# A change to a kernel

A Trainium2 kernel in Tile for eight cores. Each change is traced through the code before it is run; then its result is given, and at the end why.

## The inputs

From the reference program:

~~~python
kernel_name = 'mk_flamingo_gated_d1_seqx_r2_539c44'
~~~

The reference program's inputs, by name, type and shape, before any split over the cores:

~~~text
x: bfloat16 [16, 256, 2048]
ctx_4096: bfloat16 [16, 256, 2048]
g_xattn: bfloat16 [1]
g_ffn: bfloat16 [1]
L0_xattn_Wq: bfloat16 [256, 256]
L0_xattn_bq: bfloat16 [256]
L0_xattn_Wk: bfloat16 [256, 256]
L0_xattn_bk: bfloat16 [256]
L0_xattn_Wv: bfloat16 [256, 256]
L0_xattn_bv: bfloat16 [256]
L0_xattn_Wo: bfloat16 [256, 256]
L0_xattn_bo: bfloat16 [256]
L0_ffn_router_weight: bfloat16 [64, 2048]
L0_ffn_router_bias: bfloat16 [64]
L0_ffn_expert_bias: bfloat16 [64, 2048]
~~~

## The kernel

This version passes the check below.

~~~python
from itertools import chain, islice
from concourse import mybir
import concourse.bass as bass
import concourse.tile as tile
from concourse.libnrt import logical_to_physical_core_id
from concourse.masks import make_identity
from concourse.replica_groups import CoreAddress, get_dma_mask_from_physical
BF = mybir.dt.bfloat16
F32 = mybir.dt.float32
ENG = mybir.EngineType
ALU = mybir.AluOpType
ACT = mybir.ActivationFunctionType
C, T, E, NU = 256, 2048, 64, 4
TH = T // 2
HD = 32
QW, KW = 47, 64
NW = 22
NP = NW // 2
GRP = ((0, 4), (4, 4), (8, 3))
NG = len(GRP)
PADK = QW * (NW - 1) + KW
PADQ = QW * NW
CW = 1060
PADF = T + 15
EPS = 1e-5
DOWN = 2.0 ** -27
CHUNKS = ((0, 512), (512, 1024), (1024, PADK))
def input_shard_spec():
    return {}
def target(arm, rank):
    n4 = int(arm) // 128
    base = arm.logical - arm.logical % 8
    p = logical_to_physical_core_id(base + rank, n4)
    t = CoreAddress.from_physical(p)
    return t.pnc, t.rid, get_dma_mask_from_physical(int(arm) % 128, p)
def kernel(tc, ins, outs):
    nc = tc.nc
    out = outs[0]
    x_d, c_d = ins["x"], ins["ctx_4096"]
    rw_d, eb_d = ins["L0_ffn_router_weight"], ins["L0_ffn_expert_bias"]
    wd = {k: ins["L0_xattn_W" + k] for k in "qkvo"}
    bd = {k: ins["L0_xattn_b" + k] for k in "qkvo"}
    const = tc.alloc_tile_pool(name="const", bufs=1)
    work = tc.alloc_tile_pool(name="work", bufs=1)
    psum = tc.alloc_tile_pool(name="psum", bufs=1, space=bass.MemoryType.PSUM)
    def g_bank(shape, dt=F32):
        return psum.tile(shape, dt, name="g", bufs=6)
    NS = 2 * NU
    land, bigs = [], []
    for s in range(NS):
        if s < NS // 2:
            land.append([nc.dram_tensor(f"land{s}_{q}", (128, 2, TH), BF, kind="Internal")[:, :, :] for q in range(4)])
        else:
            big = const.tile([128, 3, 2, TH + 2], BF, name=f"land{s}")
            own = const.tile([128, 1, TH + 2], BF, name=f"land{s}_0")
            land.append([own[:]] + [big[:, q] for q in range(3)])
            bigs.append(big)
            last_big, last_own = big, own
    nc.vector.memset(last_big[:, :, :, TH:TH + 2], 0.0)
    nc.vector.memset(last_own[:, :, TH:TH + 2], 0.0)
    ident = const.tile([128, 128], BF, name="ident")
    make_identity(nc, ident[:])
    xall = const.tile([128, NU, 2, TH + 2], BF, name="xall")
    call = const.tile([128, NU, 2, CW], BF, name="call")
    xs = [xall[:, u] for u in range(NU)]
    cs = [call[:, u] for u in range(NU)]
    nc.vector.memset(call[:, :, :, 0:16], 0.0)
    nc.vector.memset(call[:, :, :, 1040:CW], 0.0)
    sumw = const.tile([128, 2, E], F32, name="sumw")
    kps = [const.tile([128, 2, PADK + 1], BF, name=f"kp{u}") for u in range(NU)]
    vps = [const.tile([128, NP, C], BF, name=f"vp{u}") for u in range(NU)]
    qps = [const.tile([128, 2, PADQ], BF, name=f"qp{u}") for u in range(NU)]
    s1 = const.tile([128, 2, NU, 2, 2], F32, name="s1")
    ex = [const.tile([128, 2, 2, E + 2], F32, name=f"ex{u}") for u in range(NU)]
    rows = const.tile([128, 2, NU, 2, 2], F32, name="rows")
    wraw = {k: const.tile([128, 2, C], BF, name="wraw" + k) for k in "kvqo"}
    def load_w(eng, k):
        eng.dma_start(out=wraw[k][:], in_=wd[k][:, :].rearrange("(t p) c -> p t c", p=128))
    pid = nc.sync.partition_id()
    b0 = (pid // 2) * 4
    hf = pid % 2
    def load_x(u):
        nc.sync.dma_start(out=xs[u][:, :, 0:TH], in_=x_d[bass.ds(b0 + u, 1), :, bass.ds(hf * TH, TH)].rearrange("o (t p) c -> p (o t) c", p=128))
    def load_c(u):
        nc.sync.dma_start(out=cs[u][:, :, bass.ds(16 - hf * 16, 1040)], in_=c_d[bass.ds(b0 + u, 1), :, bass.ds(hf * 1008, 1040)].rearrange("o (t p) c -> p (o t) c", p=128))
    warm = const.tile([1, 1], F32, name="warm")
    nc.vector.memset(warm[:], 0.0)
    brow = {k: const.tile([2, 128], BF, name="brow" + k) for k in "qkvo"}
    gg = const.tile([128, 2], BF, name="gg")
    bvr = const.tile([1, C], BF, name="bvr")
    rw = const.tile([E, TH], BF, name="rw")
    eb = const.tile([E + 1, TH], BF, name="eb")
    def load_b(eng, k):
        eng.dma_start(out=brow[k][:], in_=bd[k][:].rearrange("(t p) -> t p", p=128))
    load_b(nc.scalar, "k")
    load_w(nc.scalar, "k")
    load_x(0)
    load_c(0)
    xother = qps[NU - 1][:, :, 0:TH]
    nc.sync.dma_start(out=xother, in_=x_d[bass.ds(b0, 1), :, bass.ds(TH - hf * TH, TH)].rearrange("o (t p) c -> p (o t) c", p=128))
    load_w(nc.sync, "q")
    load_w(nc.sync, "v")
    nc.scalar.activation(warm[:], warm[:], ACT.Exp)
    for k in "qvo":
        load_b(nc.gpsimd, k)
    load_c(1)
    load_x(1)
    load_w(nc.sync, "o")
    nc.sync.dma_start(out=rw[:], in_=rw_d[:, bass.ds(hf * TH, TH)])
    load_x(2)
    load_x(3)
    load_c(2)
    load_c(3)
    nc.sync.dma_start(out=eb[0:E, :], in_=eb_d[:, bass.ds(hf * TH, TH)])
    nc.gpsimd.dma_start(out=bvr[:], in_=bd["v"][:].unsqueeze(0))
    nc.gpsimd.dma_start(out=gg[:, 0:1], in_=ins["g_xattn"][:].partition_broadcast(128))
    nc.gpsimd.dma_start(out=gg[:, 1:2], in_=ins["g_ffn"][:].partition_broadcast(128))
    rbb = const.tile([128, E], BF, name="rbb")
    nc.gpsimd.dma_start(out=rbb[:], in_=ins["L0_ffn_router_bias"][:].partition_broadcast(128))
    hv = const.tile([128, 2], F32, name="hv")
    for arm in tc.SwitchCoreId([ENG.Pool], n=256):
        nc.gpsimd.memset(hv[:, 0:1], float(arm.logical % 2))
        nc.gpsimd.memset(hv[:, 1:2], float(1 - arm.logical % 2))
    band = const.tile([128, 8, QW], BF, name="band")
    nc.gpsimd.memset(band[:], 0.0)
    for g in range(2):
        sl = band[g * KW:(g + 1) * KW]
        nc.gpsimd.affine_select(out=sl, in_=sl, pattern=[[0, 8], [-1, QW]], base=0, channel_multiplier=1, compare_op=ALU.is_ge, fill=-1e30)
        nc.gpsimd.affine_select(out=sl, in_=sl, pattern=[[0, 8], [1, QW]], base=15, channel_multiplier=-1, compare_op=ALU.is_ge, fill=-1e30)
    sel = const.tile([128, 9, 32], BF, name="sel")
    nc.vector.memset(sel[:], 0.0)
    nc.vector.memset(sel[:].rearrange("p a b -> p (a b)")[:, 0:8 * 33:33], DOWN)
    nc.vector.memset(sel[:, 8, 0:1], DOWN)
    nc.vector.memset(sel[:, 8, 8:32], DOWN)
    nc.vector.memset(sel[:, 0, 6:32], DOWN)
    rsel = const.tile([128, 8, 4, 32], BF, name="rsel")
    nc.gpsimd.memset(rsel[:], 0.0)
    nc.gpsimd.affine_select(out=rsel[:], in_=rsel[:], pattern=[[-1, 8], [-32, 4], [0, 32]], base=0, channel_multiplier=1, compare_op=ALU.not_equal, fill=1.0)
    onef = const.tile([128, 128], BF, name="onef")
    nc.vector.memset(onef[:], 1.0)
    mhalf = const.tile([128, 8], F32, name="mhalf")
    nc.vector.memset(mhalf[:], -0.5)
    padi = const.tile([1, 2, KW], BF, name="padi")
    nc.vector.memset(padi[:], 0.0)
    nc.vector.memset(padi[:, 0, 0:8], 1.0)
    nc.vector.memset(padi[:, 1, 8 + TH - QW * (NW - 1):KW], 1.0)
    nc.vector.tensor_scalar(out=padi[:, 0, :], in0=padi[:, 0, :], scalar1=hv[0:1, 1:2], scalar2=None, op0=ALU.mult)
    nc.vector.tensor_scalar(out=padi[:, 1, :], in0=padi[:, 1, :], scalar1=hv[0:1, 0:1], scalar2=None, op0=ALU.mult)
    consts = []
    wT = {}
    def transpose_w(k):
        ps = g_bank([128, 2, C], BF)
        for ot in range(2):
            for ct in range(2):
                nc.tensor.transpose(ps[:, ct, ot * 128:(ot + 1) * 128], wraw[k][:, ot, ct * 128:(ct + 1) * 128], ident[:])
        return ps
    def weight(k):
        ps = transpose_w(k)
        wT[k] = const.tile([128, 2, C], BF, name="wT" + k)
        nc.scalar.copy(wT[k][:], ps[:])
    bcol = const.tile([128, 4, 2], BF, name="bcol")
    bias = const.tile([128, 4, 2], F32, name="bias")
    def bias_columns(ks):
        ps = g_bank([128, 4, 2], BF)
        for i, k in enumerate("qkvo"):
            if k in ks:
                nc.tensor.transpose(ps[:, i, :], brow[k][:], ident[0:2, 0:2])
                nc.scalar.copy(bcol[:, i, :], ps[:, i, :])
                nc.scalar.copy(bias[:, i, :], ps[:, i, :])
    nbv = const.tile([1, C], BF, name="nbv")
    tg = const.tile([128, 2], F32, name="tg")
    tgd = const.tile([128, 1], F32, name="tgd")
    def late_consts():
        nc.vector.memset(eb[E:E + 1, :], 1.0)
        nc.scalar.activation(tg[:], gg[:], ACT.Tanh)
        nc.vector.tensor_scalar(out=tgd[:], in0=tg[:, 0:1], scalar1=DOWN, scalar2=None, op0=ALU.mult)
        ps = transpose_w("o")
        wT["o"] = const.tile([128, 2, C], BF, name="wTo")
        nc.vector.tensor_scalar(out=wT["o"][:], in0=ps[:], scalar1=tgd[:], scalar2=None, op0=ALU.mult)
        yield "c"
        ps = g_bank([128, 2])
        for ot in range(2):
            for ct in range(2):
                nc.tensor.matmul(ps[:, ot:ot + 1], lhsT=wT["o"][:, ct, ot * 128:(ot + 1) * 128], rhs=bcol[:, 2, ct:ct + 1], start=ct == 0, stop=ct == 1)
        bo2 = const.tile([128, 2], F32, name="bo2")
        nc.vector.tensor_scalar(out=bo2[:], in0=ps[:], scalar1=1.0 / DOWN, scalar2=None, op0=ALU.mult)
        nc.vector.scalar_tensor_tensor(out=bo2[:], in0=bias[:, 3, :], scalar=tg[:, 0:1], in1=bo2[:], op0=ALU.mult, op1=ALU.add)
        yield "c"
        wrT = const.tile([128, 8, E], BF, name="wrT")
        ps = g_bank([128, 8, E], BF)
        for j in range(8):
            nc.tensor.transpose(ps[:, j, :], rw[:, j * 128:(j + 1) * 128], ident[0:E, 0:E])
        nc.vector.tensor_copy(wrT[:], ps[:])
        yield "c"
        yield "c"
        ps = g_bank([128, E])
        for j in range(8):
            nc.tensor.matmul(ps[:], lhsT=onef[:], rhs=wrT[:, j, :], start=j == 0, stop=j == 7)
        nc.vector.tensor_copy(sumw[:, 0, :], ps[:])
        exchange(sumw[:, 1, :], sumw[:, 0, :], 37)
        consts.extend((bo2, wrT))
        yield "c"
    def gaps(n):
        for _ in range(n):
            yield "gap"
    def merge(mine, theirs, res, n, rs):
        d = work.tile([128, n], F32, name="mrg", bufs=2)
        tc.keep_in_program_order(nc.vector.tensor_tensor(out=d[:], in0=mine[:, :, 0], in1=theirs[:, :, 0], op=ALU.subtract))
        tc.keep_in_program_order(nc.vector.tensor_tensor(out=res, in0=mine, in1=theirs, op=ALU.add))
        nc.vector.tensor_tensor(out=d[:], in0=d[:], in1=d[:], op=ALU.mult)
        nc.vector.scalar_tensor_tensor(out=d[:], in0=d[:], scalar=EPS, in1=res[:, :, 1], op0=ALU.add, op1=ALU.add)
        nc.gpsimd.tensor_tensor(out=rs, in0=d[:], in1=mhalf[:, 0:n], op=ALU.pow)
    def half_stats(u):
        st = work.tile([128, 2, 2, 6], F32, name="st1", bufs=2)
        for ct in range(2):
            for j in range(2):
                i_ = nc.vector.bn_stats(out=st[:, ct, j, :], in_=xs[u][:, ct, j * 512:(j + 1) * 512])
                if ct + j == 0:
                    tc.keep_in_program_order(i_)
            nc.vector.bn_aggr(out=s1[:, 0, u, ct, :], in_=st[:, ct])
            if not ct:
                yield "s"
        nc.vector.tensor_scalar(out=s1[:, 0, u], in0=s1[:, 0, u], scalar1=0.5, scalar2=None, op0=ALU.mult)
    def flat(a):
        return a.rearrange("p u t k -> p (u t) k")
    def first_rows():
        st = work.tile([128, 2, 4, 6], F32, name="st0", bufs=1)
        mv = rows[:, 0, 0]
        for j in range(4):
            for ct in range(2):
                nc.vector.bn_stats(out=st[:, ct, j, :], in_=(xs[0], xother)[j // 2][:, ct, j % 2 * 512:(j % 2 + 1) * 512])
        for ct in range(2):
            nc.vector.bn_aggr(out=mv[:, ct, :], in_=st[:, ct])
        nc.vector.tensor_scalar(out=mv[:, :, 1], in0=mv[:, :, 1], scalar1=EPS, scalar2=None, op0=ALU.add)
        nc.gpsimd.tensor_tensor(out=mv[:, :, 1], in0=mv[:, :, 1], in1=mhalf[:, 0:2], op=ALU.pow)
    def other_rows():
        for u in range(1, NU):
            yield from half_stats(u)
            yield "s"
        exchange(s1[:, 1, 1:NU], s1[:, 0, 1:NU], 36)
        yield from gaps(4)
        r = flat(rows[:, 0, 1:NU])
        merge(flat(s1[:, 0, 1:NU]), flat(s1[:, 1, 1:NU]), r, 2 * (NU - 1), r[:, :, 1])
    def proj_k(u):
        ct_, kp = cs[u], kps[u]
        for c0, c1 in CHUNKS:
            for ot in range(2):
                ps = g_bank([128, 512])
                for ct in range(2):
                    nc.tensor.matmul(ps[:, 0:c1 - c0], lhsT=wT["k"][:, ct, ot * 128:(ot + 1) * 128], rhs=ct_[:, ct, 8 + c0:8 + c1], start=ct == 0, stop=ct == 1)
                nc.scalar.activation(kp[:, ot, c0:c1], ps[:, 0:c1 - c0], ACT.Identity, bias=bias[:, 1, ot:ot + 1])
                yield "k"
        nc.vector.tensor_scalar(out=kp[:, :, 0:8], in0=kp[:, :, 0:8], scalar1=hv[:, 0:1], scalar2=None, op0=ALU.mult)
        nc.vector.tensor_scalar(out=kp[:, :, 8 + TH:PADK], in0=kp[:, :, 8 + TH:PADK], scalar1=hv[:, 1:2], scalar2=None, op0=ALU.mult)
    def proj_v(u):
        ct_, vp = cs[u], vps[u]
        for i0 in range(0, NP, 2):
            if u and i0 == 2:
                mhl = q_scale(u)
            if u and i0 == 8:
                q_bias(u, mhl)
            n = min(2, NP - i0)
            ps = g_bank([128, 2, C])
            for i in range(n):
                p = i0 + i
                pad = {0: 0, NP - 1: 1}.get(p)
                for ct in range(2):
                    for g in range(2):
                        t0 = 8 + (2 * p + g) * QW
                        nc.tensor.matmul(ps[g * KW:(g + 1) * KW, i, :], lhsT=ct_[:, ct, t0:t0 + KW], rhs=wT["v"][:, ct, :], start=ct == 0, stop=ct == 1 and (pad is None or pad != g),
                                         tile_position=(0, g * KW))
                if pad is not None:
                    nc.tensor.matmul(ps[pad * KW:(pad + 1) * KW, i, :], lhsT=padi[:, pad, :], rhs=nbv[:], start=False, stop=True, tile_position=(0, pad * KW))
            (nc.vector.tensor_copy if i0 % 4 else nc.scalar.copy)(vp[:, i0:i0 + n, :], ps[:, 0:n, :])
            yield (u, "v", i0)
    wqss, qbs = {}, {}
    def q_scale(u):
        nc.gpsimd.memset(qps[u][:, :, TH:PADQ], 0.0)
        wqs = wqss[u] = work.tile([128, 2, C], BF, name="wqs", bufs=2)
        mhl = work.tile([128, 2, 2], BF, name="mhl", bufs=2)
        mean = rows[:, 0, u, :, 0]
        for ct in range(2):
            nc.vector.tensor_scalar(out=wqs[:, ct, :], in0=wT["q"][:, ct, :], scalar1=rows[:, 0, u, ct, 1:2], scalar2=None, op0=ALU.mult)
        nc.vector.tensor_copy(mhl[:, :, 0], mean)
        nc.vector.tensor_tensor(out=mhl[:, :, 1], in0=mean, in1=mhl[:, :, 0], op=ALU.subtract)
        return mhl
    def q_bias(u, mhl):
        qb = qbs[u] = work.tile([128, 2], F32, name="qb", bufs=2)
        ps = g_bank([128, 2, 2])
        for ot in range(2):
            for ct in range(2):
                nc.tensor.matmul(ps[:, ot, :], lhsT=wqss[u][:, ct, ot * 128:(ot + 1) * 128], rhs=mhl[:, ct, :], start=ct == 0, stop=ct == 1)
        nc.vector.tensor_tensor(out=qb[:], in0=bias[:, 0, :], in1=ps[:, :, 0], op=ALU.subtract)
        nc.vector.tensor_tensor(out=qb[:], in0=qb[:], in1=ps[:, :, 1], op=ALU.subtract)
    def proj_q(u):
        x_, qp, wqs, qb = xs[u], qps[u], wqss[u], qbs[u]
        for j in range(2):
            for ot in range(2):
                ps = g_bank([128, 512])
                for ct in range(2):
                    nc.tensor.matmul(ps[:], lhsT=wqs[:, ct, ot * 128:(ot + 1) * 128], rhs=x_[:, ct, j * 512:(j + 1) * 512], start=ct == 0, stop=ct == 1)
                nc.scalar.activation(qp[:, ot, j * 512:(j + 1) * 512], ps[:], ACT.Identity, bias=qb[:, ot:ot + 1])
                yield (u, "q", j, ot)
    def scores(b, k):
        kp, qp = kps[b], qps[b]
        p0, n_ = GRP[k]
        n = n_ * QW
        S = [g_bank([128, 512]) for r in range(4)]
        for r in range(4):
            nc.tensor.matmul(S[r][:, 0:2 * n], lhsT=ident[:], rhs=band[:, 0:2 * n_].rearrange("p w q -> p (w q)"), start=True, stop=False, skip_group_check=True)
        for hh in range(2):
            for i in range(n_):
                for r in range(4):
                    for g in range(2):
                        w = 2 * (p0 + i) + g
                        nc.tensor.matmul(S[r][g * KW:(g + 1) * KW, hh * n + i * QW:hh * n + (i + 1) * QW], lhsT=kp[r * HD:(r + 1) * HD, hh, w * QW:w * QW + KW],
                                         rhs=qp[r * HD:(r + 1) * HD, hh, w * QW:(w + 1) * QW], start=False, stop=True, skip_group_check=True, tile_position=(r * HD, g * KW))
        P = []
        for r in range(4):
            p = work.tile([128, 2 * n], BF, name="p", bufs=8)
            nc.scalar.activation(p[:], S[r][:, 0:2 * n], ACT.Exp, scale=HD ** -0.5)
            P.append(p)
        return P
    def mix(b, k, P):
        vp, qp = vps[b], qps[b]
        p0, n_ = GRP[k]
        n = n_ * QW
        o = psum.tile([128, 1024], F32, name="o", bufs=1)
        d = o[:, 448:576].rearrange("p (g q) -> p g q", g=2)[:, :, 0:QW]
        for i in range(n_):
            for hh in range(2):
                for r in range(4):
                    h = 4 * hh + r
                    for g in range(2):
                        nc.tensor.matmul(o[r * HD:(r + 1) * HD, g * 576 + hh * n + i * QW:g * 576 + hh * n + (i + 1) * QW], lhsT=vp[g * KW:(g + 1) * KW, p0 + i, h * HD:(h + 1) * HD],
                                         rhs=P[r][g * KW:(g + 1) * KW, hh * n + i * QW:hh * n + (i + 1) * QW], start=True, stop=True, tile_position=(g * KW, r * HD))
        for m in range(2 * n_):
            for r in range(4):
                for g in range(2):
                    nc.tensor.matmul(d[r * HD:(r + 1) * HD, g, :], lhsT=sel[g * KW:(g + 1) * KW, 8 if m == 0 and n_ == 4 else m, :],
                                     rhs=P[r][g * KW:(g + 1) * KW, m * QW:(m + 1) * QW], start=m == 0, stop=m == 2 * n_ - 1, tile_position=(g * KW, r * HD))
        rec = work.tile([128, 2, QW], BF, name="rec", bufs=2)
        with nc.allow_low_precision(reason="the reciprocal is a bf16 matmul operand"):
            nc.vector.reciprocal(rec[:], d)
        t0, t1 = 2 * p0 * QW, 2 * (p0 + n_) * QW
        for g in range(2):
            dst = qp[:, :, t0:t1].rearrange("p h (i g q) -> p h g i q", g=2, q=QW)[:, :, g]
            nc.scalar.copy(dst, o[:, g * 576:g * 576 + 2 * n].rearrange("p (h i q) -> p h i q", h=2, q=QW))
        return rec
    def normalise(b, k, rec):
        qp = qps[b]
        p0, n_ = GRP[k]
        t0, t1 = 2 * p0 * QW, 2 * (p0 + n_) * QW
        for hh in range(2):
            rp = g_bank([128, 512])
            for i in range(n_):
                nc.tensor.matmul(rp[:, i * 2 * QW:(i + 1) * 2 * QW], lhsT=rsel[:, hh * n_ + i].rearrange("p r c -> p (r c)"), rhs=rec[:].rearrange("p g q -> p (g q)"), start=True, stop=True)
            nc.vector.tensor_tensor(out=qp[:, hh, t0:t1], in0=qp[:, hh, t0:t1], in1=rp[:, 0:t1 - t0], op=ALU.mult)
    x2Ts = [None] * NU
    def residual(u, bo_, wait):
        x_, ao = xs[u], qps[u]
        x2T = x2Ts[u] = work.tile([128, 8, C], BF, name="x2T", bufs=2)
        st = work.tile([128, 2, 2, 6], F32, name="st2", bufs=2)
        def flip(j):
            ps = g_bank([128, 4, C], BF)
            for i in range(4):
                for ot in range(2):
                    nc.tensor.transpose(ps[:, i, ot * 128:(ot + 1) * 128], x_[:, ot, (4 * j + i) * 128:(4 * j + i + 1) * 128], ident[:])
            nc.scalar.copy(x2T[:, 4 * j:4 * j + 4, :], ps[:])
        for j in range(2):
            for ot in range(2):
                ps = g_bank([128, 512])
                for ct in range(2):
                    nc.tensor.matmul(ps[:], lhsT=wT["o"][:, ct, ot * 128:(ot + 1) * 128], rhs=ao[:, ct, j * 512:(j + 1) * 512], start=ct == 0, stop=False)
                nc.tensor.matmul(ps[:], lhsT=ident[:], rhs=x_[:, ot, j * 512:(j + 1) * 512], start=False, stop=True)
                nc.scalar.activation(x_[:, ot, j * 512:(j + 1) * 512], ps[:], ACT.Identity, bias=bo_[:, ot:ot + 1])
                nc.vector.bn_stats(out=st[:, ot, j, :], in_=x_[:, ot, j * 512:(j + 1) * 512])
                yield (u, "o", j, ot)
            yield from gaps(wait)
            flip(j)
            yield (u, "t", j)
        mine = ex[u][:, 0]
        for ot in range(2):
            nc.vector.bn_aggr(out=mine[:, ot, 0:2], in_=st[:, ot])
        nc.vector.tensor_scalar(out=mine[:, :, 0:2], in0=mine[:, :, 0:2], scalar1=0.5, scalar2=None, op0=ALU.mult)
        nm = work.tile([128, 2], F32, name="nmh", bufs=2)
        nc.vector.tensor_scalar(out=nm[:], in0=mine[:, :, 0], scalar1=-1.0, scalar2=None, op0=ALU.mult)
        yield from gaps(wait + 1)
        ps = g_bank([128, 2, E])
        for ot in range(2):
            for j in range(8):
                nc.tensor.matmul(ps[:, ot, :], lhsT=x2T[:, j, ot * 128:(ot + 1) * 128], rhs=consts[1][:, j, :], start=j == 0, stop=j == 7)
        if u == 0:
            tc.keep_in_program_order(nc.vector.tensor_tensor(out=sumw[:, 0, :], in0=sumw[:, 0, :], in1=sumw[:, 1, :], op=ALU.add))
        for ot in range(2):
            nc.vector.scalar_tensor_tensor(out=mine[:, ot, 2:E + 2], in0=sumw[:, 0, :], scalar=nm[:, ot:ot + 1], in1=ps[:, ot, :], op0=ALU.mult, op1=ALU.add)
        if u < NU - 1:
            yield (u, "l")
        exchange(ex[u][:, 1], mine, 32 + u, land[2 * u - 1][1:] if u else ())
        if u:
            collect(u - 1, 1)
        yield "gap"
    gates = {}
    def route(u, wait):
        x_ = xs[u]
        mv = rows[:, 1, u]
        rs = work.tile([128, 2], F32, name="rs", bufs=2)
        merge(ex[u][:, 0, :, 0:2], ex[u][:, 1, :, 0:2], mv, 2, rs[:])
        nm = work.tile([128, 2], F32, name="nm", bufs=2)
        nc.vector.tensor_scalar(out=nm[:], in0=mv[:, :, 0], scalar1=-1.0, scalar2=None, op0=ALU.mult)
        raw = work.tile([128, 2, E], F32, name="raw", bufs=2)
        tc.keep_in_program_order(nc.vector.tensor_tensor(out=raw[:], in0=ex[u][:, 0, :, 2:E + 2], in1=ex[u][:, 1, :, 2:E + 2], op=ALU.add))
        if u == NU - 1:
            fsum = work.tile([128, 1], F32, name="fsum", bufs=1)
            means = work.tile([128, NU, 2], F32, name="means", bufs=1)
            nc.vector.tensor_copy(means[:], rows[:, 1, :, :, 0])
            nc.vector.reduce_sum(out=fsum[:], in_=means[:].rearrange("p u t -> p (u t)"), axis=mybir.AxisListType.X)
            nc.vector.tensor_scalar(out=x_[:, 1, TH:TH + 1], in0=fsum[:], scalar1=0.0, scalar2=None, op0=ALU.mult)
            nc.vector.tensor_scalar(out=x_[:, 1, TH + 1:TH + 2], in0=fsum[:], scalar1=0.0, scalar2=None, op0=ALU.mult)
        held = [experts(raw[:, ot, :], nm[:, ot:ot + 1], rs[:, ot:ot + 1]) for ot in range(2)]
        got = [next(held[ot]) for ot in range(2)]
        for _ in range(2):
            yield from gaps(wait)
            got = [next(held[ot]) for ot in range(2)]
        gates[u] = got
    def mix_out(u, wait):
        x_, got = xs[u], gates[u]
        mixed = [mixture(*got[ot]) for ot in range(2)]
        yield (u, "w")
        yield from gaps(wait)
        for ot in range(2):
            a, wdT = mixed[ot]
            for j in range(2):
                ps = g_bank([128, 512])
                nc.tensor.matmul(ps[:], lhsT=wdT[:], rhs=eb[:, j * 512:(j + 1) * 512], start=True, stop=True)
                sl = x_[:, ot, j * 512:(j + 1) * 512]
                nc.vector.scalar_tensor_tensor(out=sl, in0=sl, scalar=a, in1=ps[:], op0=ALU.mult, op1=ALU.add)
                yield (u, "e", ot, j)
                if ot and not j:
                    deliver(u, 0)
        yield from gaps(wait)
        deliver(u, 1)
    def mixture(cc_, wdn):
        ps = g_bank([E + 1, 128], BF)
        nc.tensor.transpose(ps[:], wdn[:], ident[:])
        wdT = work.tile([E + 1, 128], BF, name="wdT", bufs=2)
        nc.vector.tensor_copy(wdT[:], ps[:])
        return cc_[:, 2:3], wdT
    def experts(y, nm, r):
        l = work.tile([128, E], F32, name="l", bufs=2)
        yield
        first = nc.vector.scalar_tensor_tensor(out=l[:], in0=y, scalar=r, in1=rbb[:], op0=ALU.mult, op1=ALU.add)
        tc.keep_in_program_order(first)
        m8 = work.tile([128, 8], F32, name="m8", bufs=2)
        nc.vector.max(m8[:], l[:])
        nmx = work.tile([128, 1], F32, name="nmx", bufs=2)
        nc.vector.tensor_scalar(out=nmx[:], in0=m8[:, 0:1], scalar1=-1.0, scalar2=None, op0=ALU.mult)
        e = work.tile([128, E], F32, name="e", bufs=2)
        se = work.tile([128, 1], F32, name="se", bufs=2)
        nc.scalar.activation(e[:], l[:], ACT.Exp, bias=nmx[:], accum_out=se[:])
        lr = work.tile([128, E], F32, name="lr", bufs=2)
        nc.vector.match_replace(out=lr[:], in_to_replace=m8[:], in_values=l[:], imm_value=-3e38)
        yield
        sw = work.tile([128, 1], F32, name="sw", bufs=2)
        first = nc.vector.scalar_tensor_tensor(out=e[:], in0=lr[:], scalar=-2e38, in1=e[:], op0=ALU.is_le, op1=ALU.mult, accum_out=sw[:])
        tc.keep_in_program_order(first)
        wdn = work.tile([128, E + 1], BF, name="wdn", bufs=2)
        cc_ = work.tile([128, 4], F32, name="cc_", bufs=2)
        nc.vector.reciprocal(cc_[:, 0:1], se[:])
        nc.vector.tensor_scalar(out=wdn[:, 0:E], in0=e[:], scalar1=cc_[:, 0:1], scalar2=tg[:, 1:2], op0=ALU.mult, op1=ALU.mult)
        nc.vector.tensor_scalar(out=cc_[:, 1:2], in0=sw[:], scalar1=cc_[:, 0:1], scalar2=r, op0=ALU.mult, op1=ALU.mult)
        nc.vector.tensor_scalar(out=cc_[:, 2:3], in0=cc_[:, 1:2], scalar1=tg[:, 1:2], scalar2=1.0, op0=ALU.mult, op1=ALU.add)
        nc.vector.tensor_scalar(out=wdn[:, E:E + 1], in0=cc_[:, 1:2], scalar1=tg[:, 1:2], scalar2=nm, op0=ALU.mult, op1=ALU.mult)
        yield cc_, wdn
    shared = [l for ls in land for l in ls] + [e[:, 1] for e in ex] + [s1[:, 1], sumw[:, 1, :]]
    with tc.collective(replica_groups=[list(range(8))], shared_outs=shared, sems=38) as cc:
        def exchange(dst, src, sem, also=()):
            for arm in tc.SwitchCoreId([ENG.Pool], n=256):
                p, rid, mask = target(arm, arm.logical % 8 ^ 1)
                assert bin(mask).count("1") == 16
                cc.remote_dma(dst, src, remote_sem=cc.sems[sem], pid=p, routing_id=rid, dma_engine_mask=mask)
            cc.wait_inc(cc.sems[sem], 16, acquire=[dst, *also])
        def deliver(u, h):
            s = 2 * u + h
            r_ = slice(h * 128, (h + 1) * 128)
            w = land[s][0].shape[-1] if s == NS - 1 else TH
            for arm in tc.SwitchCoreId([ENG.Pool], n=256):
                rank = arm.logical % 8
                if rank:
                    p, rid, mask = target(arm, 0)
                    q = rank // 2
                    l = land[s][q]
                    cc.remote_dma(l[:, min(rank % 2, l.shape[1] - 1), 0:w], xs[u][:, h, 0:w], remote_sem=cc.sems[4 * s + q], pid=p, routing_id=rid, dma_engine_mask=mask)
            if not h or u == NU - 1:
                collect(u, h)
        def collect(u, h):
            s = 2 * u + h
            r_ = slice(h * 128, (h + 1) * 128)
            for arm in tc.SwitchCoreId([ENG.Pool, ENG.SP], n=256):
                rank = arm.logical % 8
                if rank == 0:
                    for q in range(1, 4):
                        cc.wait_inc(cc.sems[4 * s + q], 32 if q == 1 else 16, acquire=[land[s][q]])
                        nc.sync.dma_start(out=out[4 * q + u, r_, :].rearrange("p (a c) -> p a c", a=2), in_=land[s][q][:, :, 0:TH])
                    nc.sync.dma_start(out=out[u, r_, 0:TH], in_=xs[u][:, h, 0:TH])
                    for z in ([s] if u < NU - 1 else [s - 1, s] if h else []):
                        cc.wait_inc(cc.sems[4 * z], 16, acquire=[land[z][0]])
                        zr = slice(z % 2 * 128, (z % 2 + 1) * 128)
                        nc.sync.dma_start(out=out[u, zr, TH:T], in_=land[z][0][:, land[z][0].shape[1] - 1, 0:TH])
        done = set()
        def pull(gens, n=1, until=None):
            while gens and (n > 0 or (until is not None and until not in done)):
                try:
                    done.add(next(gens[0]))
                    n -= 1
                except StopIteration:
                    gens.pop(0)
        def weave(a, b):
            live = [a, b]
            while live:
                for g in list(live):
                    step = next(g, None)
                    if step is None:
                        live.remove(g)
                    else:
                        yield step
        def attention(fill, per, after):
            prev = None
            for i in range(NU * NG + 1):
                P = None
                if i < NU * NG:
                    u, k = divmod(i, NG)
                    need = (u, "q", min(1, (2 * sum(GRP[k]) * QW - 1) // 512), 1)
                    if need not in done:
                        pull(fill, 0, need)
                    P = scores(u, k)
                    pull(fill, per[0])
                if prev is not None:
                    u, k = divmod(i - 1, NG)
                    need = (u, "v", (sum(GRP[k]) - 1) // 2 * 2)
                    if need not in done:
                        pull(fill, 0, need)
                    rec = mix(u, k, prev)
                    pull(fill, per[1])
                    normalise(u, k, rec)
                    after(u, k)
                    pull(fill, per[2])
                prev = P
        fill = []
        last = []
        def after(u, k):
            if k == NG - 1 and u < NU - 1:
                bo2 = consts[0]
                res = residual(u, bo2, 0 if u + 2 < NU else 1)
                behind = chain(res, gaps(3), route(u, 1), gaps(5 if u + 2 < NU else 8), mix_out(u, 1))
                fill.append(weave(chain(proj_k(u + 2), proj_v(u + 2), proj_q(u + 2)), behind) if u + 2 < NU else behind)
            elif u == NU - 1:
                if k == 1:
                    last.append(residual(u, consts[0], 0))
                    pull(last, 2)
        with tc.manual_schedule(engines={ENG.PE}):
            with tc.high_priority():
                first_rows()
            weight("k")
            bias_columns("k")
            pull([proj_k(0)], 100)
            weight("q")
            bias_columns("qvo")
            weight("v")
            nc.vector.tensor_scalar(out=nbv[:], in0=bvr[:], scalar1=-1.0, scalar2=None, op0=ALU.mult)
            with tc.high_priority():
                mhl = q_scale(0)
            v0, q0 = [proj_v(0)], [proj_q(0)]
            pull(v0, 2)
            with tc.high_priority():
                q_bias(0, mhl)
            pull(q0, 2)
            fill += v0 + q0 + [weave(chain(proj_k(1), late_consts(), proj_v(1), proj_q(1)), other_rows())]
            attention(fill, (5, 4, 4), after)
            pull(fill, 200)
            pull(last, 100)
            pull([chain(route(NU - 1, 0), mix_out(NU - 1, 0))], 100)
    flags = const.tile([128, 8], F32, name="flags")
    nc.vector.tensor_copy(flags[:, 0:1], xs[-1][:, 1, TH:TH + 1])
    nc.vector.tensor_copy(flags[:, 1:2], last_own[:, 0, TH:TH + 1])
    nc.vector.tensor_copy(flags[:, 2:8].rearrange("p (q a) -> p q a", a=2), last_big[:, :, :, TH])
    fine = const.tile([128, 8], BF, name="fine")
    nc.vector.tensor_scalar(out=fine[:], in0=flags[:], scalar1=0.0, scalar2=None, op0=ALU.is_equal)
    ps = g_bank([1, 8])
    nc.tensor.matmul(ps[:], lhsT=onef[:, 0:1], rhs=fine[:], start=True, stop=True)
    nfine = const.tile([1, 1], F32, name="nfine")
    nc.vector.reduce_sum(out=nfine[:], in_=ps[:], axis=mybir.AxisListType.X)
    bad = const.tile([1, 1], mybir.dt.int32, name="bad")
    nc.vector.tensor_scalar(out=bad[:], in0=nfine[:], scalar1=-1.0, scalar2=8.0 * 128, op0=ALU.mult, op1=ALU.add)
    nbad = nc.values_load(bad[0:1, 0:1], min_val=0, max_val=8 * 128)
    def fp(a, n):
        return a[:, 0:2 * n].bitcast(F32)
    def safe_batch(i):
        xf = xall[:].rearrange("p u t c -> p (u t c)")
        cf = call[:].rearrange("p u t c -> p (u t c)")
        X = xf[:, 0:2 * T].rearrange("p (t c) -> p t c", t=2)
        AO = xf[:, 2 * T:4 * T].rearrange("p (t c) -> p t c", t=2)
        CT = cf[:, 0:2 * T].rearrange("p (t c) -> p t c", t=2)
        x2T = cf[:, 2 * T:4 * T].rearrange("p (j c) -> p j c", c=C)
        KF, QF, VF, tmp = (fp(l[:].rearrange("p q a c -> p (q a c)"), n) for l, n in zip(bigs, (PADF, PADF, PADF, 3072)))
        prod, mx, e, den, num, sc = (tmp[:, 512 * z:512 * (z + 1)] for z in range(6))
        for h in range(2):
            nc.sync.dma_start(out=X[:, h, 0:T], in_=x_d[bass.ds(i, 1), h * 128:(h + 1) * 128, :].rearrange("o p t -> (o p) t"))
            nc.sync.dma_start(out=CT[:, h, :], in_=c_d[bass.ds(i, 1), h * 128:(h + 1) * 128, :].rearrange("o p t -> (o p) t"))
        mv = work.tile([128, 2, 2], F32, name="mv1", bufs=2)
        def whole(src):
            r = work.tile([128, 2], F32, name="rS", bufs=2)
            for ct in range(2):
                st = work.tile([128, 4, 6], F32, name="stS", bufs=1)
                for j in range(4):
                    nc.vector.bn_stats(out=st[:, j, :], in_=src[:, ct, j * 512:(j + 1) * 512])
                nc.vector.bn_aggr(out=mv[:, ct, :], in_=st[:])
            nc.vector.tensor_scalar(out=r[:], in0=mv[:, :, 1], scalar1=EPS, scalar2=None, op0=ALU.add)
            nc.gpsimd.tensor_tensor(out=r[:], in0=r[:], in1=mhalf[:, 0:2], op=ALU.pow)
            return r
        r = whole(X)
        wq = fp(qps[0][:].rearrange("p t c -> p (t c)"), 512).rearrange("p (t c) -> p t c", t=2)
        whl = work.tile([128, 2, 2, C], BF, name="whl", bufs=1)
        mhl = work.tile([128, 2, 2], BF, name="mhl", bufs=2)
        for ct in range(2):
            nc.vector.tensor_scalar(out=wq[:, ct, :], in0=wT["q"][:, ct, :], scalar1=r[:, ct:ct + 1], scalar2=None, op0=ALU.mult)
        nc.vector.tensor_copy(whl[:, 0], wq)
        nc.vector.tensor_tensor(out=whl[:, 1], in0=wq, in1=whl[:, 0], op=ALU.subtract)
        nc.vector.tensor_copy(mhl[:, :, 0], mv[:, :, 0])
        nc.vector.tensor_tensor(out=mhl[:, :, 1], in0=mv[:, :, 0], in1=mhl[:, :, 0], op=ALU.subtract)
        for ot in range(2):
            o_ = slice(ot * 128, (ot + 1) * 128)
            ps = g_bank([128, 2])
            for ct in range(2):
                for z in range(2):
                    nc.tensor.matmul(ps[:], lhsT=whl[:, z, ct, o_], rhs=mhl[:, ct, :], start=ct + z == 0, stop=ct + z == 2)
            qb = work.tile([128, 2], F32, name="qb", bufs=2)
            nc.vector.tensor_tensor(out=qb[:, 0:1], in0=bias[:, 0, ot:ot + 1], in1=ps[:, 0:1], op=ALU.subtract)
            nc.vector.tensor_tensor(out=qb[:, 0:1], in0=qb[:, 0:1], in1=ps[:, 1:2], op=ALU.subtract)
            for buf in (KF, VF):
                nc.vector.memset(buf[:, 0:8], 0.0)
                nc.vector.memset(buf[:, 8 + T:PADF], 0.0)
            for j in range(4):
                t_ = slice(j * 512, (j + 1) * 512)
                for k, buf, bi in (("k", KF, 1), ("v", VF, 2)):
                    ps = g_bank([128, 512])
                    for ct in range(2):
                        nc.tensor.matmul(ps[:], lhsT=wT[k][:, ct, o_], rhs=CT[:, ct, j * 512:(j + 1) * 512], start=ct == 0, stop=ct == 1)
                    nc.scalar.activation(buf[:, 8 + j * 512:8 + (j + 1) * 512], ps[:], ACT.Identity, bias=bias[:, bi, ot:ot + 1])
                ps = g_bank([128, 512])
                for ct in range(2):
                    for z in range(2):
                        nc.tensor.matmul(ps[:], lhsT=whl[:, z, ct, o_], rhs=X[:, ct, t_], start=ct + z == 0, stop=ct + z == 2)
                nc.scalar.activation(QF[:, t_], ps[:], ACT.Identity, bias=qb[:, 0:1])
            def dots(j, w):
                ps = g_bank([128, 512])
                nc.vector.tensor_tensor(out=prod, in0=QF[:, j * 512:(j + 1) * 512], in1=KF[:, j * 512 + w:(j + 1) * 512 + w], op=ALU.mult)
                nc.tensor.matmul(ps[:], lhsT=heads[:], rhs=prod, start=True, stop=True)
                return ps
            for j in range(4):
                for w in range(16):
                    ps = dots(j, w)
                    if w == 0:
                        nc.vector.tensor_copy(mx, ps[:])
                    else:
                        nc.vector.tensor_tensor(out=mx, in0=ps[:], in1=mx, op=ALU.max)
                for w in range(16):
                    ps = dots(j, w)
                    nc.vector.tensor_tensor(out=sc, in0=ps[:], in1=mx, op=ALU.subtract)
                    nc.scalar.activation(e, sc, ACT.Exp, scale=HD ** -0.5)
                    nc.vector.tensor_tensor(out=sc, in0=e, in1=VF[:, j * 512 + w:(j + 1) * 512 + w], op=ALU.mult)
                    if w == 0:
                        nc.vector.tensor_copy(den, e)
                        nc.vector.tensor_copy(num, sc)
                    else:
                        nc.vector.tensor_tensor(out=den, in0=den, in1=e, op=ALU.add)
                        nc.vector.tensor_tensor(out=num, in0=num, in1=sc, op=ALU.add)
                nc.vector.reciprocal(den, den)
                nc.vector.scalar_tensor_tensor(out=AO[:, ot, j * 512:(j + 1) * 512], in0=num, scalar=1.0 / DOWN, in1=den, op0=ALU.mult, op1=ALU.mult)
        for j in range(4):
            for ot in range(2):
                ps = g_bank([128, 512])
                for ct in range(2):
                    nc.tensor.matmul(ps[:], lhsT=wT["o"][:, ct, ot * 128:(ot + 1) * 128], rhs=AO[:, ct, j * 512:(j + 1) * 512], start=ct == 0, stop=False)
                nc.tensor.matmul(ps[:], lhsT=ident[:], rhs=X[:, ot, j * 512:(j + 1) * 512], start=False, stop=True)
                nc.scalar.activation(X[:, ot, j * 512:(j + 1) * 512], ps[:], ACT.Identity, bias=boS[:, ot:ot + 1])
            ps = g_bank([128, 4, C], BF)
            for k in range(4):
                for ot in range(2):
                    nc.tensor.transpose(ps[:, k, ot * 128:(ot + 1) * 128], X[:, ot, (4 * j + k) * 128:(4 * j + k + 1) * 128], ident[:])
            nc.scalar.copy(x2T[:, 4 * j:4 * j + 4, :], ps[:])
        r = whole(X)
        nm = work.tile([128, 2], F32, name="nm", bufs=2)
        nc.vector.tensor_scalar(out=nm[:], in0=mv[:, :, 0], scalar1=-1.0, scalar2=None, op0=ALU.mult)
        for ot in range(2):
            ps = g_bank([128, E])
            for j in range(16):
                nc.tensor.matmul(ps[:], lhsT=x2T[:, j, ot * 128:(ot + 1) * 128], rhs=wrS[:, j, :], start=j == 0, stop=j == 15)
            y = work.tile([128, E], F32, name="yS", bufs=1)
            nc.vector.scalar_tensor_tensor(out=y[:], in0=sumw[:, 0, :], scalar=nm[:, ot:ot + 1], in1=ps[:], op0=ALU.mult, op1=ALU.add)
            a, wdT = mixture(*list(experts(y[:], nm[:, ot:ot + 1], r[:, ot:ot + 1]))[-1])
            for j in range(4):
                ps = g_bank([128, 512])
                nc.tensor.matmul(ps[:], lhsT=wdT[:], rhs=ebS[:, j * 512:(j + 1) * 512], start=True, stop=True)
                sl = X[:, ot, j * 512:(j + 1) * 512]
                nc.vector.scalar_tensor_tensor(out=sl, in0=sl, scalar=a, in1=ps[:], op0=ALU.mult, op1=ALU.add)
        for h in range(2):
            nc.sync.dma_start(out=out[bass.ds(i, 1), h * 128:(h + 1) * 128, :].rearrange("o p t -> (o p) t"), in_=X[:, h, 0:T])
    with tc.If(nbad > 0):
        heads = const.tile([128, 128], F32, name="heads")
        nc.vector.memset(heads[:], 0.0)
        for r in range(4):
            nc.vector.memset(heads[r * HD:(r + 1) * HD, r * HD:(r + 1) * HD], 1.0)
        boS = const.tile([128, 2], F32, name="boS")
        nc.vector.tensor_scalar(out=boS[:], in0=bias[:, 3, :], scalar1=tg[:, 0:1], scalar2=None, op0=ALU.mult)
        vf = [v[:].rearrange("p a b -> p (a b)") for v in vps]
        ebS, rwS, wrS = vf[0][0:E + 1, 0:T], vf[1][0:E, 0:T], vf[2][:, 0:16 * E].rearrange("p (j e) -> p j e", e=E)
        nc.sync.dma_start(out=ebS[0:E], in_=eb_d[:, :])
        nc.vector.memset(ebS[E:E + 1], 1.0)
        nc.sync.dma_start(out=rwS, in_=rw_d[:, :])
        ps = g_bank([128, 16, E], BF)
        for j in range(16):
            nc.tensor.transpose(ps[:, j, :], rwS[:, j * 128:(j + 1) * 128], ident[0:E, 0:E])
        nc.vector.tensor_copy(wrS, ps[:])
        with tc.For_i(0, 16) as i:
            safe_batch(i)
    psum.release()
    work.release()
    const.release()
~~~

## The check

Each version is built for the chip and then run in the instruction-level simulator with its race detector on. The run must end, and the outputs must be finite and agree with the reference within bounds. A version can fail by a data race, a semaphore race, a deadlock, NaN or inf, wrong values, a read of memory that it has not written, or a refusal by the build. The simulator fills memory that was never written with NaN and refuses most reads of bytes that still belong to an earlier tile. Tile gives a tile its slot at its first write; tiles of one tag take their slots in the order in which the code first writes them, while other ready work may be reordered; a deadlock over slots is found when the kernel is built.

## Change 1, to the kernel above

~~~diff
--- before.py
+++ after.py
@@ -178,6 +178,8 @@
         wT["o"] = const.tile([128, 2, C], BF, name="wTo")
         nc.vector.tensor_scalar(out=wT["o"][:], in0=ps[:], scalar1=tgd[:], scalar2=None, op0=ALU.mult)
         yield "c"
+        bias_columns("vo")
+        yield "c"
         ps = g_bank([128, 2])
         for ot in range(2):
             for ct in range(2):
@@ -255,9 +257,9 @@
     def proj_v(u):
         ct_, vp = cs[u], vps[u]
         for i0 in range(0, NP, 2):
-            if u and i0 == 2:
+            if u and i0 == (8 if u == 1 else 2):
                 mhl = q_scale(u)
-            if u and i0 == 8:
+            if u and i0 == 10:
                 q_bias(u, mhl)
             n = min(2, NP - i0)
             ps = g_bank([128, 2, C])
@@ -436,7 +438,7 @@
                 sl = x_[:, ot, j * 512:(j + 1) * 512]
                 nc.vector.scalar_tensor_tensor(out=sl, in0=sl, scalar=a, in1=ps[:], op0=ALU.mult, op1=ALU.add)
                 yield (u, "e", ot, j)
-                if ot and not j:
+                if (ot and not j) if u < NU - 1 else (j and not ot):
                     deliver(u, 0)
         yield from gaps(wait)
         deliver(u, 1)
@@ -562,10 +564,9 @@
             with tc.high_priority():
                 first_rows()
             weight("k")
-            bias_columns("k")
+            bias_columns("kq")
             pull([proj_k(0)], 100)
             weight("q")
-            bias_columns("qvo")
             weight("v")
             nc.vector.tensor_scalar(out=nbv[:], in0=bvr[:], scalar1=-1.0, scalar2=None, op0=ALU.mult)
             with tc.high_priority():
@@ -575,7 +576,7 @@
             with tc.high_priority():
                 q_bias(0, mhl)
             pull(q0, 2)
-            fill += v0 + q0 + [weave(chain(proj_k(1), late_consts(), proj_v(1), proj_q(1)), other_rows())]
+            fill += v0 + q0 + [weave(chain(other_rows(), late_consts()), chain(proj_k(1), proj_v(1), proj_q(1)))]
             attention(fill, (5, 4, 4), after)
             pull(fill, 200)
             pull(last, 100)
~~~

### Trace

1. Hunks in order.
 - `late_consts`: adds `bias_columns("vo")` and one more `yield "c"`. It touches one "g" PSUM tile, `bcol[:, 2:4]`, `bias[:, 2:4]`, `brow["v"]` and `brow["o"]`.
 - `proj_v`: `q_scale(1)` moves from i0 2 to 8, and `q_bias(u)` moves from i0 8 to 10 for u = 1, 2, 3. It touches `rows`, tags "wqs", "mhl", "qb", and `qps[u]`.
 - `mix_out`: for u = 3, `deliver(3, 0)` moves to after ot = 0, j = 1. It touches `xs[3][:, 0]`, land[6] and sems 24 to 27.
 - Start-up: `bias_columns("kq")` replaces "k"; the "qvo" call goes.
 - `fill`: the weave is now a = `chain(other_rows(), late_consts())` and b = `chain(proj_k(1), proj_v(1), proj_q(1))`.

2. Who writes each bias column before its first read? `bias_columns` enumerates "qkvo", so "kq" fills columns 0 and 1. `proj_k(0)` reads `bias[:, 1, ...]` and `q_bias(0)` reads `bias[:, 0, :]`; both are traced later. Column 2 of `bcol` is read by the `rhs=bcol[:, 2, ct:ct + 1]` matmul, and column 3 of `bias` by `in0=bias[:, 3, :]`. Both come in the segment after `bias_columns("vo")`. `nbv` comes from `bvr`, not from column 2. `proj_v` reads neither column 2 nor column 3. The fallback's `bias[:, bi, ...]` with bi = 2 is much later. "vo" plus "kq" covers all four, each once, so these reads close.

3. Is the PSUM use legal? Each transpose writes `ps[:, i, :]`, two bf16 elements at byte 4i. The Trainium skill's PSUM page says a transpose of 2-byte elements writes aligned pairs correctly when runs are even and start on a 4-byte boundary; 0, 4, 8 and 12 satisfy that. It also clears the bank's written bits, but no accumulation group is open in this tile. The ScalarE copies read the pair just written. Tile orders same-bank access within a tile, so PE and ScalarE do not collide. Columns not transposed are not copied. The tile is one of six "g" slots, freed within the same step.

4. Is `rows[:, 0, 1]` written before `q_scale(1)` reads it? The change leaves little margin here, so both generators are counted.
 - a: `half_stats` yields once (`if not ct`), and `other_rows` yields once more per u. For u = 1, 2, 3 that is 6. The 7th `next` issues exchange 36 and yields the first gap. Gaps are yields 7 to 10. The 11th `next` runs `merge(...)`, ends `other_rows`, and runs the first segment of `late_consts`.
 - b: `proj_k(1)` yields 3 × 2 = 6. The 7th `next` does the edge scaling and i0 = 0; the 8th, 9th and 10th do i0 = 2, 4, 6; the 11th reaches i0 = 8 and calls `q_scale(1)`.
 - `weave` runs `for g in list(live)` with a first. Thus a's 11th precedes b's 11th: merge is traced at weave step 21, `q_scale` at 22. The margin is one step, but the order is fixed. The write precedes the read and Tile adds the wait.

5. Do the names in `proj_v` hold? For u = 1, `mhl` is set at i0 = 8 and used at i0 = 10. For u = 2 and 3 it is set at 2 and used at 10. NP = 11, so i0 takes 0, 2, 4, 6, 8, 10 and the branch is reached; n is 1 there. `proj_q` reads `qbs[u]` only when its first `next` runs, after `proj_v` ends. "wqs", "mhl" and "qb" have two slots, and unit u−2 has finished its projections before unit u allocates. `qps[1]` gets its zero tail at i0 = 8, before `scores(1, 2)`.

6. Is `consts` filled before `after(0, 2)` reads `consts[0]`? `late_consts` now yields 6 times, and `consts.extend` is in its 6th segment, a's 16th `next`. b has 6 + 6 + 4 = 16 yields, so the weave has 32 steps and a's 16th is step 31.
 - i = 0: `pull(fill, 5)` takes 4 steps of v0 and 1 of q0.
 - i = 1: need (0, "q", 1, 1) takes the last q0 step. Pulls 5, 4, 4 bring the weave to 13.
 - i = 2: 5, 4, 4 bring it to 26.
 - i = 3: need (1, "q", 0, 1) is b's 14th, step 28. After `scores(1, 0)`, `pull(fill, 5)` takes steps 29 to 32.
 `after(0, 2)` follows `mix(0, 2)` and `normalise`, so `consts[0]` exists. At i = 4 need (1, "q", 1, 1) is step 32, already done. No index error occurs and no loop is left without its marker.

7. Can the PE program order close a cycle with the exchanges? PE reaches `q_bias(1)` at step 24 and waits for `wqs`, which needs the Pool `pow` in merge, behind exchange 36. Exchange 36 sends `s1[:, 0, 1:NU]`, whose data depends only on `xs` loads and VectorE statistics. The peer's copy has the same needs. Exchange 37 sends `sumw[:, 0, :]`, made by PE matmuls after `q_bias(1)`; a Pool order with 37 before 36 would block. The trace has 36 at step 13 and 37 at step 31. Moreover 37's source depends through fixed PE order on the result of 36, so a dependency-respecting schedule cannot put 37 first. No cycle is found.

8. Does `residual(0)` still see the exchanged sum? It reads `sumw[:, 1, :]` after `after(0, 2)`, and exchange 37 with `acquire=[dst, ...]` is at step 31. `wT["o"]`, `tg` and the last row of `eb` are written in a's 11th `next`, before any residual, route or `mix_out`. `wrT` comes at a's 14th. All precede their readers.

9. Is `xs[3][:, 0]` final at the earlier `deliver(3, 0)`? In ot = 0, j = 0 writes columns 0:512 and j = 1 writes 512:1024. The call follows both, since `j and not ot` is true once, at (0, 1). The remaining writes are to `x_[:, 1, ...]`, disjoint from `xs[u][:, 0, 0:w]`, with w = TH for s = 6. The two sentinel columns are in half 1 and go with `deliver(3, 1)`. For u < 3 the condition is unchanged, and each half is still delivered exactly once.

10. Do the waits still match? `deliver(3, 0)` sends on sems 24 to 27. `collect(3, 0)` waits 32 on sem 25 and 16 on sems 26 and 27, though ranks 4, 5 and 6, 7 pair up there too. The mask comes from `get_dma_mask_from_physical`; only the exchange arms assert 16 bits. Two senders with 8 engines each give 16, consistent with the constant, though that helper's body is not printed. The diff changes neither masks nor totals. Sem 24 is still waited for in `collect(3, 1)` through `[s - 1, s]`. Each sem is used for a single slot.

11. Can the earlier `collect(3, 0)` block something other ranks need? Rank 0's Pool waits for ranks 2 to 7. The last exchange, sem 35, is in `residual(3)`, before `route(3)` and `mix_out(3)`, and no exchange follows. The ot = 1 work left is PE and VectorE, with `mixed` already formed for both ot. Deliveries from other ranks do not need rank 0's Pool. Slot 6 lands in its own SBUF tiles, not reused before the collects. This closes.

12. Weighing: no step ends in a fault. The riskiest new access is `q_scale(1)` reading `rows[:, 0, 1]`, one weave step after its write; `for g in list(live)` with a first, and the count of 11 against 11, close it. Next comes `consts[0]`, closed by steps 29 to 32 being pulled before `after(0, 2)`. The forecast is that the version passes, with residual doubt in unseen scheduler behaviour around the later exchange.

Verdict before the run: it passes the check (chance of passing: 88 in 100).

### Result

The version passed the check.

## Why change 1 passed

A near version read memory that it had not written, or went out of bounds:

~~~text
concourse.bass_interp.WorkerFailure: Worker process crashed during simulation: 1 (exit code 1), 2 (exit code 1), 3 (exit code 1), 4 (exit code 1), 5 (exit code 1), 6 (exit code 1), 7 (exit code 1), 8 (exit code 1)
Worker 1 raised RuntimeError: Attempt to read data for sbuf tensor rows_140 (id: 35) accessed memory that's uninitialized
(The other workers' errors are in this exception's `raised`, and on stderr.)
~~~

From that version to this one:

~~~diff
--- before.py
+++ after.py
@@ -258,7 +258,7 @@
         ct_, vp = cs[u], vps[u]
         for i0 in range(0, NP, 2):
-            if u and i0 == 2:
+            if u and i0 == (8 if u == 1 else 2):
                 mhl = q_scale(u)
-            if u and i0 == 8:
+            if u and i0 == 10:
                 q_bias(u, mhl)
             n = min(2, NP - i0)
@@ -577,5 +577,5 @@
                 q_bias(0, mhl)
             pull(q0, 2)
-            fill += v0 + q0 + [weave(chain(proj_k(1), proj_v(1), proj_q(1)), chain(other_rows(), late_consts()))]
+            fill += v0 + q0 + [weave(chain(other_rows(), late_consts()), chain(proj_k(1), proj_v(1), proj_q(1)))]
             attention(fill, (5, 4, 4), after)
             pull(fill, 200)
~~~

The fragile place is `mean = rows[:, 0, u, :, 0]` and the `scalar1=rows[:, 0, u, ct, 1:2]` read in `q_scale(1)`. Their bytes come only from the `merge(...)` at the end of `other_rows`. That generator yields 6 times for its statistics and 4 times for gaps, so merge runs in its 11th `next`.

In the near version the projections go first in `weave` and `q_scale(1)` sits at `i0 == 2`, the 8th `next`. That is weave step 15, against step 22 for merge. The read is traced before any write, so no dependency can bring the data. The message names this: tensor `rows_140` "uninitialized". By the code, the `rows[:, 0, 1]` reads in `q_scale(1)` are the only reads of `rows` traced ahead of their write.

The passing version needs both edits. With `i0 == (8 if u == 1 else 2)` the read is in the 11th `next`. With `other_rows` first, merge is step 21 and the read step 22. By count (not run), the later i0 alone gives 21 before 22, and the swap alone gives 16 before 21; both would still fail.

The kernel before the change put `late_consts()`, 5 yields, ahead of `proj_v(1)`: read at step 23, merge at 22. The deciding rule, that a read depends only on writes traced before it, is shown by the code and the message.

On a chip. No chip run of this version is shown, and a pass in the simulator leaves that open.

The trace in hindsight. The forecast was right. Step 4 decided it: its count of 11 against 11, with `for g in list(live)` taking `other_rows` first, is exactly the margin that the near version lacked.
Step 11 is false in "Rank 0's Pool waits for ranks 2 to 7". The default `cc.wait_inc` executes nothing and holds no engine; rank 0's later accesses to the acquired landing buffers wait, here the `nc.sync.dma_start` reads. Its conclusion of no blocking stands.
Step 10 rests partly on the unprinted body of `get_dma_mask_from_physical`: 8 engines per sender is a guess for sems 26 and 27, which have two senders and an announced total of 16; sem 24 also totals 16 but has one sender, rank 1, whose mask to rank 0 is asserted to have 16 bits in `exchange`. The pass settles the doubt over totals and over the later exchange 37 only for the simulator.

To carry over. When Python generators interleave the tracing and a change swaps their order or moves a read between yields, count the `next` calls up to the producer and up to the reader, including which generator goes first. Equal counts make the argument order of `weave` decisive.
